# A change to a kernel

A Trainium2 kernel in Tile. Each change is traced through the code before it is run; then its result is given, and at the end why.

## The kernel

This version passes the check below.

~~~python
import math
from contextlib import ExitStack
import concourse.bass as bass
import concourse.tile as tile
from concourse import mybir
from concourse.masks import make_identity
from concourse._compat import with_exitstack
F32 = mybir.dt.float32
BF16 = mybir.dt.bfloat16
AF = mybir.ActivationFunctionType
ALU = mybir.AluOpType
AX = mybir.AxisListType
PSUM = bass.MemoryType.PSUM
DRAM = bass.MemoryType.DRAM
P = 128
BLK = 16
EPS = 1e-5
TINY = 1e-12
DOWN = 1.0 - 2.0**-23
UP = 1.0 + 2.0**-23
STEEP = 0.47 * math.log(2.0)
LEAST = math.log(1.05 * 2.0**22)
SLOW = 1e-20
LONG = 1e30
T = 512
SG = 4
D4 = P // SG
NQ = P // D4
NG = 4
FB = 256
SPLIT = 10
END_Y = 2
PROJECTED = 43
QUIET = 9
ENOUGH = 2.0
MOST = 6.0
TAIL = 12
def blocks(ap):
    return ap.rearrange("p (n b) -> p n b", b=BLK)
def spread(scale, n):
    return scale.unsqueeze(2).to_broadcast([P, n, BLK])
def step_of(nc, pool, v, K, steep, name, bufs=1):
    m = pool.tile([P, K], BF16, tag="qm", name=f"qm_{name}", bufs=bufs)
    nc.scalar.activation(m, v, AF.Abs)
    nc.scalar.activation(m, m, AF.Exp, bias=steep, scale=STEEP)
    return m
def quantize(nc, pool, p_small, x, K, steep, name):
    n = K // BLK
    small = p_small.tile([P, 3, n], F32, tag="ah", name=f"qp_{name}")
    top, sc, rs = small[:, 0, :], small[:, 1, :], small[:, 2, :]
    nc.vector.tensor_reduce(top, blocks(x), AX.X, ALU.max, apply_absolute_value=True)
    nc.vector.tensor_scalar(sc, top, 1.0 / 6.0, TINY, ALU.mult, ALU.max)
    scs = pool.tile([P, n], F32, tag="qs", name=f"qs_{name}")
    nc.vector.tensor_copy(scs, sc)
    nc.vector.reciprocal(rs, sc)
    nc.vector.tensor_scalar(rs, rs, DOWN, None, ALU.mult)
    v = pool.tile([P, K], F32, tag="qv", name=f"qv_{name}")
    nc.vector.tensor_tensor(blocks(v), blocks(x), spread(rs, n), ALU.mult)
    m = step_of(nc, pool, v, K, steep, name, 2)
    nc.gpsimd.tensor_tensor(v, v, m, ALU.add)
    nc.gpsimd.tensor_tensor(v, v, m, ALU.subtract)
    nc.gpsimd.tensor_tensor(blocks(v), blocks(v), spread(scs, n), ALU.mult)
    return v
class Net:
    def __init__(self, tc, ctx, x, W_in, conv_w, conv_b, W_x, A_log, D_param, dt_bias, W_out,
                 w_gate, w_up, w_down, out):
        self.tc, self.nc = tc, tc.nc
        nc = self.nc
        B, L, self.DM = x.shape
        self.x = x.rearrange("b l h -> (b l) h")
        self.out = out.rearrange("b l h -> (b l) h")
        self.DI, self.DS = A_log.shape
        self.FF = w_gate.shape[0]
        self.KM, self.J, self.KF = self.DM // P, self.DI // P, self.FF // P
        self.NS = 2 * self.DS + 1
        self.H0 = conv_w.shape[2] - 1
        self.steps = L // T
        self.n = B * L // T
        self.TT = T // P
        J, DS, DM = self.J, self.DS, self.DM
        dram = ctx.enter_context(tc.tile_pool(name="scratch", bufs=1, space=DRAM))
        self.dpool = ctx.enter_context(tc.tile_pool(name="md", bufs=2, space=DRAM))
        cpool = ctx.enter_context(tc.tile_pool(name="mc", bufs=1))
        self.pool = ctx.enter_context(tc.tile_pool(name="mp", bufs=2))
        self.p_a = ctx.enter_context(tc.tile_pool(name="p_a", bufs=2, space=PSUM))
        self.p_y = ctx.enter_context(tc.tile_pool(name="p_y", bufs=1, space=PSUM))
        self.p_mm = ctx.enter_context(tc.tile_pool(name="p_mm", bufs=3, space=PSUM))
        def scratch(name, shape):
            return dram.tile(shape, F32, tag=name, name=name)
        n = range(self.n)
        self.xnT_d = [scratch(f"xnT{c}", [P, self.KM, T]) for c in n]
        self.xqT_d = [scratch(f"xqT{c}", [P, self.KM, T]) for c in n]
        self.hT_d = [scratch(f"hT{c}", [P, self.KF, T]) for c in n]
        self.r_d = [scratch(f"rd{t}", [P, DM]) for t in range(self.n * self.TT)]
        self.r_seen = set()
        self.pieces = [(f, min(FB, self.FF - f)) for f in range(0, self.FF, FB)]
        self.gu_d = [
            scratch(f"gu{i}", [P, 2, self.KM, w]) for i, (_, w) in enumerate(self.pieces)
        ]
        self.dT_d = scratch("dT", [P, self.KF, DM])
        self.weights_of = (w_gate, w_up, w_down)
        ident = cpool.tile([P, P], F32, tag="ident", name="ident")
        make_identity(nc, ident)
        self.ident = ident
        self.eps = cpool.tile([P, 1], F32, tag="eps", name="eps")
        nc.vector.memset(self.eps, EPS)
        self.steep = cpool.tile([P, 1], F32, tag="steep", name="steep")
        nc.vector.memset(self.steep, LEAST)
        self.Wx = cpool.tile([P, J, self.NS], F32, tag="Wx", name="Wx")
        nc.scalar.dma_start(self.Wx, W_x.rearrange("(j p) n -> p j n", p=P))
        self.Wout = cpool.tile([P, J, DM], F32, tag="Wout", name="Wout")
        nc.scalar.dma_start(self.Wout, W_out.rearrange("(j p) m -> p j m", p=P))
        self.cw = cpool.tile([P, J, self.H0 + 1], F32, tag="cw", name="cw")
        nc.scalar.dma_start(self.cw, conv_w.rearrange("(j p) o c -> p j (o c)", p=P))
        vecs = []
        for name, v in (("cb", conv_b), ("dtb", dt_bias), ("Dp", D_param)):
            vt = cpool.tile([P, J], F32, tag=name, name=name)
            nc.scalar.dma_start(vt, v.rearrange("(j p) -> p j", p=P))
            vecs.append(vt)
        self.cb, self.dtb, Dp = vecs
        self.A = cpool.tile([P, J * NQ, NG], F32, tag="A", name="A")
        self.state = cpool.tile([P, J * NQ, NG], F32, tag="state", name="state")
        A_all = self.pool.tile([P, J * NQ, DS], F32, tag="z", name="A_all", bufs=1)
        for s in range(SG):
            rows = slice(s * D4, (s + 1) * D4)
            nc.scalar.dma_start(A_all[rows], A_log.rearrange("(g d) n -> d g n", d=D4))
            nc.scalar.activation(
                self.A[rows],
                A_all[rows].rearrange("d g (q s) -> d g q s", s=SG)[:, :, :, s],
                AF.Exp,
            )
        nc.vector.tensor_scalar(self.A, self.A, -1.0, -SLOW, ALU.mult, ALU.min)
        self.long = cpool.tile([P, NQ // 2], F32, tag="long", name="long")
        nc.vector.memset(self.long, LONG)
        self.over = cpool.tile([P, J, self.H0], F32, tag="over", name="over")
        self.summed = cpool.tile([P, D4], F32, tag="summed", name="summed")
        nc.vector.tensor_tensor(self.summed, ident[:, :D4], ident[:, D4 : 2 * D4], ALU.add)
        for s in range(2, SG):
            nc.vector.tensor_tensor(
                self.summed, self.summed, ident[:, s * D4 : (s + 1) * D4], ALU.add
            )
        self.Dd = cpool.tile([P, J, P], F32, tag="Dd", name="Dd")
        for j in range(J):
            nc.vector.tensor_scalar(self.Dd[:, j, :], ident, Dp[:, j : j + 1], None, ALU.mult)
        self.Win_v = W_in.rearrange("(k p) n -> p k n", p=P)
    def transposed(self, pp, src, n, name):
        nc = self.nc
        st = pp.tile([P, 8, P], F32, tag="st", name=f"st_{name}")
        for k0 in range(0, n, 4):
            kn = min(4, n - k0)
            pt = self.p_mm.tile([P, 4, P], F32, tag="mm", name=f"pt_{name}_{k0}")
            for k in range(kn):
                nc.tensor.transpose(pt[:, k, :], src[:, (k0 + k) * P : (k0 + k + 1) * P], self.ident)
            nc.scalar.copy(st[:, k0 : k0 + kn, :], pt[:, :kn, :])
        return st
    def prepare_gate_up(self, pp, g, r0):
        nc = self.nc
        w = self.weights_of[g]
        rn = min(2, self.KF - r0)
        wt = pp.tile([P, 2, self.DM], F32, tag="wt", name=f"wt_{g}_{r0}")
        nc.sync.dma_start(
            wt[:, :rn, :], w[r0 * P : (r0 + rn) * P, :].rearrange("(r p) k -> p r k", p=P)
        )
        flat = wt[:, :rn, :].rearrange("p r k -> p (r k)")
        wq = quantize(nc, pp, self.p_a, flat, rn * self.DM, self.steep, f"w{g}_{r0}")
        st = self.transposed(pp, wq, rn * self.KM, f"{g}_{r0}")
        for r in range(rn):
            f, o = divmod((r0 + r) * P, FB)
            nc.sync.dma_start(
                self.gu_d[f][:, g, :, o : o + P], st[:, r * self.KM : (r + 1) * self.KM, :]
            )
    def prepare_down(self, pp, r, k0):
        nc = self.nc
        kn = min(8, self.KF - k0)
        wt = pp.tile([P, 2 * self.DM], F32, tag="wt", name=f"wt_d_{r}_{k0}")
        nc.sync.dma_start(
            wt[:, : kn * P], self.weights_of[2][r * P : (r + 1) * P, k0 * P : (k0 + kn) * P]
        )
        wq = quantize(nc, pp, self.p_a, wt[:, : kn * P], kn * P, self.steep, f"wd_{r}_{k0}")
        st = self.transposed(pp, wq, kn, f"d_{r}_{k0}")
        nc.sync.dma_start(self.dT_d[:, k0 : k0 + kn, r * P : (r + 1) * P], st[:, :kn, :])
    def normalize(self, pp, c, half):
        nc = self.nc
        G = self.TT // 2
        H = self.DM
        name = f"{c}_{half}"
        t0 = c * T + half * G * P
        xg = pp.tile([P, G, H], F32, tag="wt", name=f"xg_{name}")
        nc.sync.dma_start(xg, self.x[t0 : t0 + G * P, :].rearrange("(i p) h -> p i h", p=P))
        stats = pp.tile([P, G, 6], F32, tag="stat", name=f"stat_{name}")
        mv = pp.tile([P, G, 2], F32, tag="mv", name=f"mv_{name}")
        for i in range(G):
            nc.vector.bn_stats(stats[:, i, :], xg[:, i, :])
            nc.vector.bn_aggr(mv[:, i, :], stats[:, i, :])
        var = mv[:, :, 1]
        rstd = pp.tile([P, G], F32, tag="rstd", name=f"rstd_{name}")
        nc.scalar.activation(rstd, var, AF.Sqrt, bias=self.eps)
        nc.vector.reciprocal(rstd, rstd)
        err = pp.tile([P, G], F32, tag="err", name=f"err_{name}")
        nc.vector.tensor_tensor(err, rstd, rstd, ALU.mult)
        nc.vector.scalar_tensor_tensor(err, var, EPS, err, ALU.add, ALU.mult)
        nc.vector.tensor_scalar(err, err, -0.5, 1.5, ALU.mult, ALU.add)
        nc.vector.tensor_tensor(rstd, rstd, err, ALU.mult)
        xn = pp.tile([P, G, H], F32, tag="wa", name=f"xn_{name}")
        for i in range(G):
            nc.vector.tensor_scalar(
                xn[:, i, :], xg[:, i, :], mv[:, i, 0:1], rstd[:, i : i + 1],
                ALU.subtract, ALU.mult,
            )
        flat = xn.rearrange("p i h -> p (i h)")
        xq = quantize(nc, pp, self.p_a, flat, G * H, self.steep, f"x{name}")
        for src, dst in ((flat, self.xnT_d), (xq, self.xqT_d)):
            st = self.transposed(pp, src, G * self.KM, f"{dst[c].name}_{half}")
            for i in range(G):
                o = (half * G + i) * P
                nc.sync.dma_start(
                    dst[c][:, :, o : o + P], st[:, i * self.KM : (i + 1) * self.KM, :]
                )
    def later(self, n, work, bank=None, key=None, act=0.0):
        self.due.setdefault(self.now + n, []).append((work, bank, key, act))
        if not self.timed:
            self.issue()
    def issue(self):
        used, kept = 0.0, []
        while self.due.get(self.now):
            item = work, bank, key, act = self.due[self.now].pop(0)
            if key in [i[2] for i in kept] or (act and used >= ENOUGH and self.timed):
                kept.append(item)
                continue
            used += act
            work()
            for b in bank or ():
                b[1] = False
        self.due.pop(self.now, None)
        if kept:
            self.due[self.now + 1] = kept + self.due.get(self.now + 1, [])
        if not self.timed and self.due:
            self.now = min(self.due)
            self.issue()
    def bank(self, shape, name):
        assert self.room()
        b = [self.p_mm.tile(shape, F32, tag="mm", name=name), True]
        self.banks.append(b)
        return b
    def room(self, whose=None):
        return whose in self.partly or len(self.banks) < 3 or not self.banks[-3][1]
    def part(self, whose, us):
        self.partly.add(whose)
        yield us
        self.partly.remove(whose)
    def begin(self, c):
        nc = self.nc
        s = Step()
        s.c, s.first, s.last = c, c % self.steps == 0, c % self.steps == self.steps - 1
        s.xT = self.pool.tile([P, self.KM, T], F32, tag="xT", name=f"xT_{c}", bufs=1)
        nc.sync.dma_start(s.xT, self.xnT_d[c])
        s.xc = self.pool.tile([P, self.J, T], F32, tag="xc", name=f"xc_{c}", bufs=1)
        s.z, s.xz_d, s.dd_d, s.reps = {}, [None] * self.J, [None] * self.J, [None] * self.J
        s.B, s.C, s.active, s.convolved = [None] * NG, [None] * NG, 0, 0
        s.carry = [None] * self.J
        return s
    def weights(self, s, j, off, name):
        w = self.pool.tile([P, self.KM, P], F32, tag="w", name=f"w{name}_{s.c}_{j}", bufs=3)
        self.nc.sync.dma_start(w, self.Win_v[:, :, off + j * P : off + (j + 1) * P])
        return w
    def project_x(self, s, j, w):
        nc, c, H0 = self.nc, s.c, self.H0
        b = self.bank([P, T], f"px_{c}_{j}")
        px = b[0]
        for k in range(self.KM):
            nc.tensor.matmul(
                px, w[:, k, :], s.xT[:, k, :], start=(k == 0), stop=(k == self.KM - 1)
            )
        def convolve():
            ca = s.xc[:, j, :]
            nc.scalar.activation(
                ca, px, AF.Identity, bias=self.cb[:, j : j + 1], scale=self.cw[:, j, H0 : H0 + 1]
            )
            taps = []
            for k in range(H0):
                if k % 2 == 0:
                    tile_ = self.pool.tile([P, 2, T], F32, tag="dd", name=f"taps_{c}_{j}_{k}")
                taps.append(tile_[:, k % 2, :])
                nc.scalar.activation(taps[k], px, AF.Copy, scale=self.cw[:, j, k : k + 1])
            def add():
                over = self.over[:, j, :]
                tt = nc.gpsimd.tensor_tensor
                for k in range(H0):
                    tt(ca[:, H0 - k :], ca[:, H0 - k :], taps[k][:, : T - H0 + k], ALU.add)
                if not s.first:
                    tt(ca[:, :H0], ca[:, :H0], over, ALU.add)
                if not s.last:
                    nc.gpsimd.tensor_copy(over, taps[0][:, T - H0 :])
                    for k in range(1, H0):
                        tt(over[:, : H0 - k], over[:, : H0 - k], taps[k][:, T - H0 + k :], ALU.add)
                s.convolved += 1
            self.later(1, add, key="a")
        self.later(1, convolve, [b], "a", 2.8)
    def project_z(self, s, j, w):
        nc, c = self.nc, s.c
        h, i = divmod(j, 2)
        b = self.bank([P, T], f"pz_{c}_{j}")
        for k in range(self.KM):
            nc.tensor.matmul(
                b[0], w[:, k, :], s.xT[:, k, :], start=(k == 0), stop=(k == self.KM - 1)
            )
        def copy():
            if i == 0:
                s.z[h] = self.pool.tile([P, 2, T], F32, tag="z", name=f"z_{c}_{h}", bufs=1)
            nc.scalar.copy(s.z[h][:, i, :], b[0])
        self.later(1, copy, [b], "a", 0.6)
    def silus(self, s, h):
        nc = self.nc
        if s.convolved < 2 * (h + 1):
            self.later(1, lambda: self.silus(s, h), None, "a", 4.7)
            return
        xs, z = s.xc[:, 2 * h : 2 * h + 2, :], s.z[h]
        nc.scalar.activation(xs, xs, AF.Silu)
        nc.scalar.activation(z, z, AF.Silu)
        def store():
            for i, j in enumerate((2 * h, 2 * h + 1)):
                d = self.dpool.tile([P, 2, T], F32, tag=f"xz{j}", name=f"xz_{s.c}_{j}")
                nc.sync.dma_start(d[:, 0, :], s.xc[:, j, :])
                nc.sync.dma_start(d[:, 1, :], z[:, i, :])
                s.xz_d[j] = d
        s.active += 1
        self.later(1, store, key="a")
    def parameters(self, s):
        nc, c = self.nc, s.c
        b = self.bank([P, T], f"ps_{c}")
        ps = b[0]
        for j in range(self.J):
            nc.tensor.matmul(
                ps[: self.NS, :], self.Wx[:, j, :], s.xc[:, j, :],
                start=(j == 0), stop=(j == self.J - 1),
            )
            if j == 3:
                yield from self.part("ahead", 3.5)
        def store():
            ssm = self.pool.tile([P, T], F32, tag="row", name=f"ssm_{c}", bufs=1)
            nc.scalar.copy(ssm[: self.NS, :], ps[: self.NS, :])
            s.ssm_d = self.dpool.tile([self.NS, T], F32, tag="ssm_d", name=f"ssm_d_{c}")
            nc.sync.dma_start(s.ssm_d, ssm[: self.NS, :])
        def row():
            s.row = self.pool.tile([P, T], F32, tag="row", name=f"row_{c}", bufs=1)
            nc.sync.dma_start(
                s.row, s.ssm_d[2 * self.DS : self.NS, :].to_broadcast([P, T])
            )
        self.later(1, store, [b], "a", 0.6)
        self.later(2, row, key="a")
        for h in range(self.J // 2):
            self.later(4 + 3 * h, lambda h=h: self.steps_of(s, h), None, "a", 4.0)
    def fetch_bc(self, s, name, q):
        t = self.pool.tile([P, T], F32, tag=f"{name}{q}", name=f"{name}{q}_{s.c}", bufs=1)
        for i in range(SG):
            r = (self.DS if name == "C" else 0) + q * SG + i
            self.nc.sync.dma_start(
                t[i * D4 : (i + 1) * D4, :], s.ssm_d[r : r + 1, :].to_broadcast([D4, T])
            )
        (s.C if name == "C" else s.B)[q] = t
    def steps_of(self, s, h):
        nc, c = self.nc, s.c
        dds = []
        for j in (2 * h, 2 * h + 1):
            dd = self.pool.tile([P, 2, T], F32, tag="dd", name=f"dd_{c}_{j}")
            nc.scalar.activation(dd[:, 0, :], s.row, AF.Softplus, bias=self.dtb[:, j : j + 1])
            dds.append(dd)
        def rest():
            for j, dd in zip((2 * h, 2 * h + 1), dds):
                nc.gpsimd.tensor_tensor(dd[:, 1, :], dd[:, 0, :], s.xc[:, j, :], ALU.mult)
                d = self.dpool.tile([P, 2, T], F32, tag=f"ddd{j}", name=f"ddd_{c}_{j}")
                nc.sync.dma_start(d, dd)
                s.dd_d[j] = d
        self.later(1, rest, key="a")
    def fetch(self, s, j, n):
        if n == 0:
            s.reps[j] = self.pool.tile([P, NQ, 2, T], F32, tag="rep", name=f"rep_{s.c}_{j}")
        self.nc.sync.dma_start(
            s.reps[j][n * D4 : (n + 1) * D4], s.dd_d[j].rearrange("(g d) o t -> d g o t", d=D4)
        )
    def separate(self, s, j):
        nc = self.nc
        if not s.first:
            v = s.carry[j] = self.pool.tile(
                [P, NQ // 2, NG], F32, tag="carry", name=f"carry_{s.c}_{j}"
            )
            for i in range(NQ // 2):
                nc.scalar.activation(
                    v[:, i, :], self.A[:, j * NQ + 2 * i + 1, :], AF.Exp,
                    scale=s.reps[j][:, 2 * i + 1, 0, 0:1],
                )
        nc.scalar.copy(s.reps[j][:, 1::2, 0, 0], self.long)
    def ahead(self, s):
        ws = [self.weights(s, 0, 0, "x"), self.weights(s, 0, self.DI, "z"),
              self.weights(s, 1, 0, "x")]
        yield 0.0
        for j in range(self.J):
            self.project_x(s, j, ws[0])
            if j + 1 < self.J:
                ws.append(self.weights(s, j + 1, self.DI, "z"))
            yield 3.5
            self.project_z(s, j, ws[1])
            del ws[:2]
            if j + 2 < self.J:
                ws.append(self.weights(s, j + 2, 0, "x"))
            if j % 2:
                self.later(3, lambda h=j // 2: self.silus(s, h), None, "a", 4.7)
            yield 3.5
        while s.active < self.J // 2:
            yield 0.0
        yield from self.parameters(s)
        yield 3.5
    def make_u(self, s, j, q, h):
        u = self.pool.tile([P, 2, T], F32, tag="u", name=f"u_{s.c}_{j}_{q}_{h}", bufs=3)
        self.nc.gpsimd.tensor_tensor(
            u, s.reps[j][:, h : h + 2, 1, :], s.B[q].unsqueeze(1).to_broadcast([P, 2, T]), ALU.mult
        )
        self.us.append(u)
    def make_a(self, s, j, q, h):
        nc = self.nc
        if q == h == 0:
            self.separate(s, j)
        ah = self.p_a.tile([P, 2, T], F32, tag="ah", name=f"ah_{s.c}_{j}_{q}_{h}")
        for i in range(2):
            g = j * NQ + h + i
            nc.scalar.activation(
                ah[:, i, :], s.reps[j][:, h + i, 0, :], AF.Exp, scale=self.A[:, g, q : q + 1]
            )
        if not s.first:
            first = self.us[len(self.ahs)][:, 1, 0:1]
            nc.scalar.activation(
                first, self.state[:, j * NQ + h + 1, q : q + 1], AF.Identity, bias=first,
                scale=s.carry[j][:, h // 2, q : q + 1],
            )
        self.ahs.append(ah)
    def scan(self, s, j, q, h):
        nc = self.nc
        ah, u = self.ahs.pop(0), self.us.pop(0)
        g = j * NQ + h
        a = ah.rearrange("p i t -> p (i t)")
        nc.vector.tensor_tensor_scan(
            a, a, u.rearrange("p i t -> p (i t)"),
            0.0 if s.first else self.state[:, g, q : q + 1], ALU.mult, ALU.add,
        )
        if not s.last:
            nc.vector.tensor_copy(self.state[:, g : g + 2, q], ah[:, :, T - 1])
        hc = self.pool.tile([P, 2, T], F32, tag="hc", name=f"hc_{s.c}_{j}_{q}_{h}", bufs=4)
        nc.vector.tensor_tensor(hc, ah, s.C[q].unsqueeze(1).to_broadcast([P, 2, T]), ALU.mult)
        s.hcs.append(hc)
    def sum_states(self, s, j, q):
        nc, c = self.nc, s.c
        hcs = [s.hcs.pop(0) for _ in range(2)]
        if q == 0:
            s.py = self.p_y.tile([P, T], F32, tag="py", name=f"py_{c}_{j}")
            nc.tensor.matmul(s.py, self.Dd[:, j, :], s.xcr, start=True, stop=False)
        for i in range(NQ):
            nc.tensor.matmul(
                s.py[i * D4 : (i + 1) * D4, :], self.summed, hcs[i // 2][:, i % 2, :],
                start=False, stop=(q == NG - 1),
            )
        if q == 0 and j + 1 < self.J:
            self.later(1, lambda: self.fetch_x(s, j + 1))
        if q == NG - 1:
            self.later(1, lambda: self.gate(s, j))
    def fetch_x(self, s, j):
        s.xcr = self.pool.tile([P, T], F32, tag="xcr", name=f"xcr_{s.c}_{j}", bufs=1)
        self.nc.sync.dma_start(s.xcr, s.xz_d[j][:, 0, :])
    def fetch_z(self, s, j):
        s.zr = self.pool.tile([P, T], F32, tag="zr", name=f"zr_{s.c}_{j}", bufs=1)
        self.nc.sync.dma_start(s.zr, s.xz_d[j][:, 1, :])
    def gate(self, s, j):
        if j == 0:
            s.y = self.pool.tile([P, self.J, T], F32, tag="y", name=f"y_{s.c}", bufs=1)
        self.nc.vector.tensor_tensor(s.y[:, j, :], s.py, s.zr, ALU.mult)
        if j + 1 < self.J:
            self.later(1, lambda: self.fetch_z(s, j + 1))
    def rest(self, pool, t):
        seen = t in self.r_seen
        r = pool.tile([P, self.DM], F32, tag="r", name=f"r_{t}_{seen}")
        self.nc.sync.dma_start(r, self.r_d[t] if seen else self.x[t * P : (t + 1) * P, :])
        return r
    def add(self, t, r, b):
        nc = self.nc
        tok = slice(t * P, (t + 1) * P)
        seen = t in self.r_seen
        self.r_seen.add(t)
        self.later(1, lambda: nc.vector.tensor_tensor(r, r, b[0], ALU.add), [b], t)
        self.later(2, lambda: nc.sync.dma_start(self.out[tok, :] if seen else self.r_d[t], r), key=t)
    def finish(self, s):
        nc = self.nc
        rs = [self.rest(self.pool, s.c * self.TT)]
        yield 0.0
        for i in range(self.TT):
            t = s.c * self.TT + i
            if i:
                rs.append(self.rest(self.pool, t))
            b = self.bank([P, self.DM], f"po_{t}")
            for j in range(self.J):
                nc.tensor.matmul(
                    b[0], s.y[:, j, i * P : (i + 1) * P], self.Wout[:, j, :],
                    start=(j == 0), stop=(j == self.J - 1),
                )
                if j == 3:
                    yield from self.part("finish", 3.6)
            self.add(t, rs[i], b)
            yield 3.6
    def gate_up(self, fp, chunks):
        nc = self.nc
        order = [(c, n) for c in chunks for n in range(len(self.pieces))]
        xq = {}
        loads = []
        full, stored = [], []
        def load_x(c, pair):
            xq[pair] = fp.tile([P, self.KM, T // 2], F32, tag=f"xq{pair}", name=f"xq_{c}_{pair}",
                               bufs=1)
            nc.sync.dma_start(xq[pair], self.xqT_d[c][:, :, pair * T // 2 : (pair + 1) * T // 2])
        def load(c, n, g):
            w = fp.tile(
                [P, self.KM, self.pieces[n][1]], F32, tag="gu", name=f"w{'gu'[g]}_{c}_{n}", bufs=3
            )
            nc.sync.dma_start(w, self.gu_d[n][:, g])
            loads.append(w)
        def matmuls(c, n, w, g, pair):
            width = self.pieces[n][1]
            b = self.bank([P, 2, width], f"p{'gu'[g]}_{c}_{n}_{pair}")
            for i in range(2):
                for k in range(self.KM):
                    nc.tensor.matmul(
                        b[0][:, i, :], xq[pair][:, k, i * P : (i + 1) * P], w[:, k, :],
                        start=(k == 0), stop=(k == self.KM - 1),
                    )
            return b
        def silus(c, n, h, pg):
            h.append(fp.tile(
                [P, self.TT, self.pieces[n][1]], F32, tag="h", name=f"h_{c}_{n}", bufs=3
            ))
            for pair in range(2):
                nc.scalar.activation(h[0][:, 2 * pair : 2 * pair + 2, :], pg[pair][0], AF.Silu)
        def times(h, pair, b):
            rows = h[0][:, 2 * pair : 2 * pair + 2, :]
            nc.vector.tensor_tensor(rows, rows, b[0], ALU.mult)
        def scales(c, n, h, pu):
            K = self.TT * self.pieces[n][1]
            blk = K // BLK
            flat = h[0].rearrange("p i f -> p (i f)")
            top, up = pu[:, 0, :blk], pu[:, 1, :blk]
            nc.vector.tensor_reduce(top, blocks(flat), AX.X, ALU.max, apply_absolute_value=True)
            sc = fp.tile([P, blk], F32, tag="sc", name=f"sc_{c}_{n}")
            nc.vector.tensor_scalar(sc, top, 1.0 / 6.0, TINY, ALU.mult, ALU.max)
            nc.vector.tensor_scalar(up, sc, UP, None, ALU.mult)
            nc.vector.reciprocal(top, up)
            v = flat
            m = []
            tt = nc.gpsimd.tensor_tensor
            nc.vector.tensor_tensor(blocks(v), blocks(flat), spread(top, blk), ALU.mult)
            self.later(1, lambda: m.append(step_of(nc, fp, v, K, self.steep, f"{c}_{n}")), None, "g", 2.1)
            self.later(2, lambda: tt(v, v, m[0], ALU.add), key="g")
            self.later(3, lambda: tt(v, v, m[0], ALU.subtract), key="g")
            self.later(4, lambda: tt(blocks(v), blocks(v), spread(sc, blk), ALU.mult), key="g")
            self.later(4, lambda: full.append((c, n, v)), key="g")
        def put(c, n, hq):
            width = self.pieces[n][1]
            hv = hq.rearrange("p (i f) -> p i f", f=width)
            stored.append(n)
            st = fp.tile([P, FB // P, T], F32, tag="hT", name=f"hT_{c}_{n}", bufs=1)
            k0 = self.pieces[n][0] // P
            nb = width // P
            for d in range(nb):
                b = self.bank([P, T], f"pth_{c}_{n}_{d}")
                for i in range(self.TT):
                    nc.tensor.transpose(
                        b[0][:, i * P : (i + 1) * P], hv[:, i, d * P : (d + 1) * P], self.ident
                    )
                self.later(1, lambda d=d, b=b: nc.scalar.copy(st[:, d, :], b[0]), [b], "g", 0.6)
                if d == nb - 1:
                    self.later(2, lambda: nc.sync.dma_start(
                        self.hT_d[c][:, k0 : k0 + nb, :], st[:, :nb, :]
                    ), key="g")
                yield 0.6
        for pair in range(2):
            load_x(order[0][0], pair)
        load(*order[0], 0)
        for i, (c, n) in enumerate(order):
            while i - len(stored) == 3:
                if full:
                    yield from put(*full.pop(0))
                else:
                    yield 0.0
            load(c, n, 1)
            wg, wu = loads[0], loads[1]
            if i + 1 < len(order):
                load(*order[i + 1], 0)
            pg, h = [], []
            for pair in range(2):
                pg.append(matmuls(c, n, wg, 0, pair))
                self.hold = pair == 0
                if pair:
                    self.later(
                        1, lambda c=c, n=n, h=h, pg=pg: silus(c, n, h, pg), pg, "g", 3.8
                    )
                yield 3.6 * self.pieces[n][1] / FB
            if full:
                yield from put(*full.pop(0))
            for pair in range(2):
                while not self.room():
                    yield 0.0
                b = matmuls(c, n, wu, 1, pair)
                if pair == 0:
                    self.later(1, lambda h=h, b=b: times(h, 0, b), [b], "g")
                else:
                    self.later(1, lambda h=h, b=b: times(h, 1, b), None, "g")
                    self.later(1, lambda c=c, n=n, h=h, b=b: scales(c, n, h, b[0]), [b], "g")
                if n == len(self.pieces) - 1 and i + 1 < len(order):
                    load_x(order[i + 1][0], pair)
                yield 3.6 * self.pieces[n][1] / FB
            del loads[:2]
            if full and n == len(self.pieces) - 1:
                yield from put(*full.pop(0))
        while full or self.due:
            if full:
                yield from put(*full.pop(0))
            else:
                yield 0.0
    def downs(self, fp, dT, tiles):
        nc = self.nc
        hs = []
        def load(t):
            c, i = divmod(t, self.TT)
            h = fp.tile([P, self.KF, P], F32, tag="hTr", name=f"hTr_{t}")
            nc.sync.dma_start(h, self.hT_d[c][:, :, i * P : (i + 1) * P])
            hs.append(h)
        load(tiles[0])
        for i, t in enumerate(tiles):
            if i + 1 < len(tiles):
                load(tiles[i + 1])
            h = hs.pop(0)
            r = self.rest(fp, t)
            b = self.bank([P, self.DM], f"pod_{t}")
            for k in range(self.KF):
                nc.tensor.matmul(
                    b[0], h[:, k, :], dT[:, k, :], start=(k == 0), stop=(k == self.KF - 1)
                )
                if k in (3, 7):
                    yield from self.part("other", 3.6)
            self.add(t, r, b)
            yield 2.8
    def run(self):
        tc, nc, n = self.tc, self.nc, self.n
        KF = self.KF
        self.due, self.now, self.timed, self.banks, self.hold = {}, 0, False, [], False
        self.partly = set()
        self.us, self.ahs, self.step = [], [], {}
        with tc.tile_pool(name="prep", bufs=2) as pp:
            for half in range(2):
                self.normalize(pp, 0, half)
            s = self.step[0] = self.begin(0)
            first = self.ahead(s)
            work = [lambda g=g, r=r: self.prepare_gate_up(pp, g, r)
                    for r in range(0, KF, 2) for g in range(2)]
            work += [lambda r=r, k=k: self.prepare_down(pp, r, k)
                     for r in range(self.KM) for k in range(0, KF, 8)]
            work += [lambda c=c, h=h: self.normalize(pp, c, h)
                     for c in range(1, n) for h in range(2)]
            for w in work:
                w()
                next(first, None)
            for _ in first:
                pass
            for q in range(NG):
                self.fetch_bc(s, "B", q)
                self.fetch_bc(s, "C", q)
            for i in range(SG):
                self.fetch(s, 0, i)
            self.fetch_x(s, 0)
        self.timed = True
        pairs = [(c, j, q, h) for c in range(n) for j in range(self.J) for q in range(NG)
                 for h in range(0, NQ, 2)]
        per = len(pairs) // n
        costs = [sum(14.4 * w / FB + 0.6 * (w // P) for _, w in self.pieces) * n, 10.0 * n * self.TT]
        with ExitStack() as ffn:
            fp = ffn.enter_context(tc.tile_pool(name="ff", bufs=2))
            with tc.manual_schedule():
                self.make_u(s, *pairs[0][1:])
                self.make_u(s, *pairs[1][1:])
                self.make_a(s, *pairs[0][1:])
                self.sweep(pairs, range(SPLIT * per), self.gate_up(fp, range(n)), costs[0])
        with ExitStack() as ffn:
            fp = ffn.enter_context(tc.tile_pool(name="fd", bufs=2))
            dT = fp.tile([P, KF, self.DM], F32, tag="dT", name="dT", bufs=1)
            nc.sync.dma_start(dT, self.dT_d)
            tiles = [c * self.TT + i for c in [*range(SPLIT, n), *range(SPLIT)]
                     for i in range(self.TT)]
            with tc.manual_schedule():
                self.sweep(
                    pairs, range(SPLIT * per, n * per), self.downs(fp, dT, tiles), costs[1]
                )
                last = self.step[n - 1]
                self.sum_states(last, self.J - 1, NG - 1)
                self.advance()
                self.advance()
                for _ in self.finish(last):
                    self.advance()
                while self.due:
                    self.advance()
    def advance(self):
        self.issue()
        self.now += 1
    def sweep(self, pairs, now, others, cost):
        per = len(pairs) // self.n
        sums = NG * self.J * 1.1 + self.J * 0.9
        left = cost + len(now) // per * (29.0 + 64.0 + sums)
        slots = len(now) - TAIL
        credit = 0.0
        for g in now:
            c, j, q, h = pairs[g]
            s, k = self.step[c], g % per
            if k == 0:
                s.hcs = []
                if c + 1 < self.n:
                    self.step[c + 1] = self.begin(c + 1)
                ends = self.finish(self.step[c - 1]) if c else iter([0.0])
                next(ends)
                nexts = self.ahead(self.step[c + 1]) if c + 1 < self.n else iter(())
                put = ended = 0.0
            self.fetches(c, k)
            if g + 2 < len(pairs):
                self.make_u(self.step[pairs[g + 2][0]], *pairs[g + 2][1:])
            if g + 1 < len(pairs):
                self.make_a(self.step[pairs[g + 1][0]], *pairs[g + 1][1:])
            self.scan(s, j, q, h)
            self.issue()
            done = left
            credit = min(credit + max(left, 0.0) / max(slots, 1), MOST)
            slots -= 1
            summed = h == 0 and g
            if summed:
                pc, pj, pq, _ = pairs[g - 1]
                left -= 1.1 if pq else 2.0
                if pq == NG - 1:
                    self.sum_states(self.step[pc], pj, pq)
            if k == QUIET - 5 and c + 1 < self.n:
                next(nexts)
            if k == QUIET:
                assert next(ends, None) is None
            due = 29.0 * (k - END_Y + 1) / (QUIET - END_Y) if END_Y <= k < QUIET and c else 0.0
            while left > done - credit or ended < due:
                if self.hold or "other" in self.partly:
                    of, d = others, "other"
                elif END_Y <= k < QUIET and c:
                    of, d = ends, "finish"
                elif k >= QUIET and put < 64.0 * (k - QUIET + 1) / (PROJECTED - QUIET):
                    of, d = nexts, "ahead"
                else:
                    of, d = others, "other"
                if not self.room(d):
                    break
                d = next(of, 0.0)
                if of is ends:
                    ended += d
                if d == 0.0 and of is nexts:
                    d = next(others, 0.0) if self.room("other") else 0.0
                elif of is nexts:
                    put += d
                left -= d
                if d == 0.0:
                    break
            credit -= done - left
            if summed and pq < NG - 1:
                self.sum_states(self.step[pc], pj, pq)
            self.now += 1
        more = True
        while more:
            if self.room("other"):
                more = next(others, None) is not None
            self.advance()
    def fetches(self, c, k):
        s, nxt = self.step[c], self.step.get(c + 1)
        j, i = k // 8 + 1, k % 8
        if i < SG:
            if j < self.J:
                self.fetch(s, j, i)
            elif nxt is not None:
                self.fetch(nxt, 0, i)
        if k == 0 and c:
            self.fetch_bc(s, "C", NG - 1)
        if k == END_Y:
            self.fetch_z(s, 0)
        if nxt is not None and j == self.J:
            if i == 4:
                self.fetch_x(nxt, 0)
            if i % 2:
                self.fetch_bc(nxt, "B", i // 2)
            elif i:
                self.fetch_bc(nxt, "C", i // 2 - 1)
class Step:
    pass
@with_exitstack
def mamba_ffn_kernel(
    ctx: ExitStack,
    tc: tile.TileContext,
    x: bass.AP,
    W_in: bass.AP,
    conv_w: bass.AP,
    conv_b: bass.AP,
    W_x: bass.AP,
    A_log: bass.AP,
    D_param: bass.AP,
    dt_bias: bass.AP,
    W_out: bass.AP,
    w_gate: bass.AP,
    w_up: bass.AP,
    w_down: bass.AP,
    out: bass.AP,
):
    Net(
        tc, ctx, x, W_in, conv_w, conv_b, W_x, A_log, D_param, dt_bias, W_out, w_gate, w_up,
        w_down, out,
    ).run()
_INS = [
    "L0_attn_x", "L0_attn_W_in", "L0_attn_conv_w", "L0_attn_conv_b", "L0_attn_W_x",
    "L0_attn_A_log", "L0_attn_D_param", "L0_attn_dt_bias", "L0_attn_W_out",
    "L0_ffn_w_gate", "L0_ffn_w_up", "L0_ffn_w_down",
]
def kernel(**inputs):
    import numpy as _np
    import concourse.bacc as _bacc
    import concourse.tile as _tile
    from concourse import mybir as _mybir
    from concourse.bass_utils import run_bass_kernel_spmd as _run
    nc = _bacc.Bacc("TRN2", target_bir_lowering=False, num_devices=1)
    arrays, args = {}, []
    for name in _INS:
        a = _np.ascontiguousarray(inputs[name])
        arrays[f"in_{name}_dram"] = a
        args.append(
            nc.dram_tensor(
                f"in_{name}_dram", a.shape, _mybir.dt.from_np(a.dtype), kind="ExternalInput"
            ).ap()
        )
    args.append(
        nc.dram_tensor(
            "out_0_dram", inputs["L0_attn_x"].shape, _mybir.dt.float32, kind="ExternalOutput"
        ).ap()
    )
    with _tile.TileContext(nc) as tc:
        mamba_ffn_kernel(tc, *args)
    r = _run(nc, [arrays], core_ids=[0])
    return r.results[0]["out_0_dram"]
~~~

## The check

Each version is built for the chip and then run in the instruction-level simulator with its race detector on. The run must end, and the outputs must be finite and agree with the reference within bounds. A version can fail by a data race, a semaphore race, a deadlock, NaN or inf, wrong values, a read of memory that it has not written, or a refusal by the build. The simulator fills memory that was never written with NaN and refuses most reads of bytes that still belong to an earlier tile. Tile gives a tile its slot at its first write; tiles of one tag take their slots in the order in which the code first writes them, while other ready work may be reordered; a deadlock over slots is found when the kernel is built.

## Change 1, to the kernel above

~~~diff
--- before.py
+++ after.py
@@ -117,7 +117,7 @@
             vt = cpool.tile([P, J], F32, tag=name, name=name)
             nc.scalar.dma_start(vt, v.rearrange("(j p) -> p j", p=P))
             vecs.append(vt)
-        self.cb, self.dtb, Dp = vecs
+        self.cb, self.dtb, self.Dp = vecs
         self.A = cpool.tile([P, J * NQ, NG], F32, tag="A", name="A")
         self.state = cpool.tile([P, J * NQ, NG], F32, tag="state", name="state")
         A_all = self.pool.tile([P, J * NQ, DS], F32, tag="z", name="A_all", bufs=1)
@@ -139,9 +139,6 @@
             nc.vector.tensor_tensor(
                 self.summed, self.summed, ident[:, s * D4 : (s + 1) * D4], ALU.add
             )
-        self.Dd = cpool.tile([P, J, P], F32, tag="Dd", name="Dd")
-        for j in range(J):
-            nc.vector.tensor_scalar(self.Dd[:, j, :], ident, Dp[:, j : j + 1], None, ALU.mult)
         self.Win_v = W_in.rearrange("(k p) n -> p k n", p=P)
     def transposed(self, pp, src, n, name):
         nc = self.nc
@@ -452,28 +449,26 @@
         hcs = [s.hcs.pop(0) for _ in range(2)]
         if q == 0:
             s.py = self.p_y.tile([P, T], F32, tag="py", name=f"py_{c}_{j}")
-            nc.tensor.matmul(s.py, self.Dd[:, j, :], s.xcr, start=True, stop=False)
         for i in range(NQ):
             nc.tensor.matmul(
                 s.py[i * D4 : (i + 1) * D4, :], self.summed, hcs[i // 2][:, i % 2, :],
-                start=False, stop=(q == NG - 1),
-            )
-        if q == 0 and j + 1 < self.J:
-            self.later(1, lambda: self.fetch_x(s, j + 1))
+                start=(q == 0), stop=(q == NG - 1),
+            )
         if q == NG - 1:
             self.later(1, lambda: self.gate(s, j))
-    def fetch_x(self, s, j):
-        s.xcr = self.pool.tile([P, T], F32, tag="xcr", name=f"xcr_{s.c}_{j}", bufs=1)
-        self.nc.sync.dma_start(s.xcr, s.xz_d[j][:, 0, :])
-    def fetch_z(self, s, j):
-        s.zr = self.pool.tile([P, T], F32, tag="zr", name=f"zr_{s.c}_{j}", bufs=1)
-        self.nc.sync.dma_start(s.zr, s.xz_d[j][:, 1, :])
+    def fetch_xz(self, s, j):
+        for i, name in enumerate("xz"):
+            v = self.pool.tile([P, T], F32, tag=f"{name}r", name=f"{name}r_{s.c}_{j}", bufs=1)
+            self.nc.sync.dma_start(v, s.xz_d[j][:, i, :])
+            setattr(s, f"{name}r", v)
     def gate(self, s, j):
         if j == 0:
             s.y = self.pool.tile([P, self.J, T], F32, tag="y", name=f"y_{s.c}", bufs=1)
-        self.nc.vector.tensor_tensor(s.y[:, j, :], s.py, s.zr, ALU.mult)
+        v = self.nc.vector
+        v.scalar_tensor_tensor(s.py, s.xr, self.Dp[:, j : j + 1], s.py, ALU.mult, ALU.add)
+        v.tensor_tensor(s.y[:, j, :], s.py, s.zr, ALU.mult)
         if j + 1 < self.J:
-            self.later(1, lambda: self.fetch_z(s, j + 1))
+            self.later(1, lambda: self.fetch_xz(s, j + 1))
     def rest(self, pool, t):
         seen = t in self.r_seen
         r = pool.tile([P, self.DM], F32, tag="r", name=f"r_{t}_{seen}")
@@ -548,16 +543,17 @@
             sc = fp.tile([P, blk], F32, tag="sc", name=f"sc_{c}_{n}")
             nc.vector.tensor_scalar(sc, top, 1.0 / 6.0, TINY, ALU.mult, ALU.max)
             nc.vector.tensor_scalar(up, sc, UP, None, ALU.mult)
-            nc.vector.reciprocal(top, up)
+            rs = fp.tile([P, blk], F32, tag="rs", name=f"rs_{c}_{n}")
+            nc.vector.reciprocal(rs, up)
             v = flat
             m = []
             tt = nc.gpsimd.tensor_tensor
-            nc.vector.tensor_tensor(blocks(v), blocks(flat), spread(top, blk), ALU.mult)
-            self.later(1, lambda: m.append(step_of(nc, fp, v, K, self.steep, f"{c}_{n}")), None, "g", 2.1)
-            self.later(2, lambda: tt(v, v, m[0], ALU.add), key="g")
-            self.later(3, lambda: tt(v, v, m[0], ALU.subtract), key="g")
-            self.later(4, lambda: tt(blocks(v), blocks(v), spread(sc, blk), ALU.mult), key="g")
-            self.later(4, lambda: full.append((c, n, v)), key="g")
+            self.later(1, lambda: tt(blocks(v), blocks(flat), spread(rs, blk), ALU.mult), key="g")
+            self.later(2, lambda: m.append(step_of(nc, fp, v, K, self.steep, f"{c}_{n}")), None, "g", 2.1)
+            self.later(3, lambda: tt(v, v, m[0], ALU.add), key="g")
+            self.later(4, lambda: tt(v, v, m[0], ALU.subtract), key="g")
+            self.later(5, lambda: tt(blocks(v), blocks(v), spread(sc, blk), ALU.mult), key="g")
+            self.later(5, lambda: full.append((c, n, v)), key="g")
         def put(c, n, hq):
             width = self.pieces[n][1]
             hv = hq.rearrange("p (i f) -> p i f", f=width)
@@ -671,7 +667,6 @@
                 self.fetch_bc(s, "C", q)
             for i in range(SG):
                 self.fetch(s, 0, i)
-            self.fetch_x(s, 0)
         self.timed = True
         pairs = [(c, j, q, h) for c in range(n) for j in range(self.J) for q in range(NG)
                  for h in range(0, NQ, 2)]
@@ -707,7 +702,7 @@
         self.now += 1
     def sweep(self, pairs, now, others, cost):
         per = len(pairs) // self.n
-        sums = NG * self.J * 1.1 + self.J * 0.9
+        sums = NG * self.J * 1.1
         left = cost + len(now) // per * (29.0 + 64.0 + sums)
         slots = len(now) - TAIL
         credit = 0.0
@@ -735,7 +730,7 @@
             summed = h == 0 and g
             if summed:
                 pc, pj, pq, _ = pairs[g - 1]
-                left -= 1.1 if pq else 2.0
+                left -= 1.1
                 if pq == NG - 1:
                     self.sum_states(self.step[pc], pj, pq)
             if k == QUIET - 5 and c + 1 < self.n:
@@ -784,10 +779,8 @@
         if k == 0 and c:
             self.fetch_bc(s, "C", NG - 1)
         if k == END_Y:
-            self.fetch_z(s, 0)
+            self.fetch_xz(s, 0)
         if nxt is not None and j == self.J:
-            if i == 4:
-                self.fetch_x(nxt, 0)
             if i % 2:
                 self.fetch_bc(nxt, "B", i // 2)
             elif i:
~~~

### Trace

**1. Hunks, in order.**
- `self.Dp` replaces local `Dp`, a [P, J] column set in `cpool`.
- The `Dd` tile and its build loop go.
- `sum_states` loses the `Dd` matmul. The four `summed` matmuls get `start=(q == 0)`, and the `fetch_x` chain goes.
- `fetch_xz` loads tags `xr` and `zr`, bufs=1 each.
- `gate` adds a `scalar_tensor_tensor` on `s.py`, then the product with `zr`.
- `scales` writes the reciprocal to a new SBUF tile `rs` (2 bufs). The multiply moves to GpSimd at +1, and later stages move to +2..+5.
- The prep `fetch_x(s, 0)` goes, `sums` and the charge per sum change, and `fetches` calls `fetch_xz` at `END_Y`.

**2. Names.** Does anything still use `Dp`, `Dd`, `xcr`, `fetch_x` or `fetch_z`? `Dp` was read only by the removed loop; the other uses are all in removed lines. `setattr(s, f"{name}r", v)` makes `s.xr` and `s.zr`, the names `gate` reads.

**3. Accumulation start.** `s.py` is [128, 512] fp32, one bank. At q=0, matmul i writes partitions 32i..32i+31 with start set. The Trainium skill's PSUM page says such a matmul clears the bits of its bank only on the quadrants it writes. So i=1 clears quadrant 1 and leaves quadrant 0 alone. At q=1, 2, 3 each quadrant has start=False and set bits, so it adds. Each quadrant receives exactly one matmul per q, so no second start wipes a partial sum. Every partition is overwritten at q=0, so nothing stale or unwritten is read.

**4. The D term.** `scalar_tensor_tensor(s.py, s.xr, self.Dp[:, j:j+1], s.py, mult, add)` gives xr·D + py. The argument order matches the existing `err` call. Row p of `Dp[:, j]` is channel jP+p, row p of `xz_d[j][:, 0, :]` is the same channel, and `py` row 32i+d is channel 32i+d of block j. Operands: one PSUM tensor input, one SBUF tensor, an SBUF scalar and a 4-byte PSUM output, all starting at partition 0. That is legal for VectorE. The in-place form covers identical elements.

**5. Who fills `xr` before `gate`?** Eight pairs per j (NG=4, two h values).
- j=0: `fetch_xz(s, 0)` at k=2. The sum of q=3 runs at k=8 and the gate at k=9.
- j=1: `later(1, ...)` from that gate fetches at k=10, its gate is at k=17.
- Last, taking J=8: gate(6) at k=57, fetch at 58, gate(7) at k=1 of the next chunk. The next `fetch_xz(·, 0)` is at k=2.

With one slot per tag, each new write comes after the previous gate in code order, so no slot cycle arises. In chunk 0, `xz_d[0]` was stored during prep. The final chunk has `sum_states`, two `advance()` calls and then `finish`; the second `advance` issues gate(7).

**6. `py` single slot.** After gate(j) at k=8(j+1)+1, q=0 of j+1 is summed at k=8(j+1)+2. Its first write therefore follows the last read. The vector write of `py` also precedes the new start matmul, on a tile whose dependencies are tracked.

**7. DRAM tiles.** `xz{j}` is a tag in a DRAM pool, and each chunk makes its own tile. Chunk c's block 7 is read at k=58 of c, while chunk c+1 stores into its own tile. Chunk c+2 stores during c+1, after that read.

**8. GpSimd multiply.** Could it touch PSUM? `top` and `up` live in the bank `pu`, but the multiply now reads `rs`, `fp.tile(..., tag="rs")`, in SBUF. `v` is `h`, also SBUF. The vector engine reads `up` inside `scales`, before `b[1] = False`. Each Q7 core works on its own partitions in consecutive elementwise operations, so no stale cross-core read arises. The value is the same product by 1/(sc·UP).

**9. Slot life of `sc`, `rs`, `qm`.** With scales(n) at slot t, `rs` is last read at t+1. `sc`, two buffers, is now last read at t+5. Could scales(n+2) be issued first, giving a slot deadlock? The sizes are not printed. The parts at k 3 and 7 and the widths suggest FF near 1408, five pieces of 256 and one of 128. The tightest pair of pieces then costs 7.2+14.4 plus puts, about 23 to 24. With 16 chunks the allowance is roughly (1373+1282)/628 = 4.2 per slot. `MOST` caps the saved credit at 6, and about 22 at most fits in four slots before the sums' charge. So scales(n+2) falls at t+5 or later. At equality the read was appended earlier, and `key="g"` holds later items of that key behind any postponed one. The mask `qm`, one buffer, is written at t+2 and read at t+3 and t+4; its span is unchanged, and scales(n+1) at t+2 would put its mask after the queued subtract.

**10. `h` and `hT`.** `h` has three buffers. `while i - len(stored) == 3` waits for a put, however late `full` fills, and `while full or self.due` keeps the generator alive for +5. `hT` has one: its DMA is at +2 while a following put's first copy is at +1, so two puts in one slot could cycle. A mid-piece put has at least two other banks between it and the next put; where there are exactly two, `banks[-3]` is the earlier put's bank, unreleased until the next slot. After an end-of-chunk put, i−len(stored) is at most 2, so the waiting loop does not follow it at once. In the closing loop each advance makes one `next`, putting the DMA ahead of the copy.

**11. Pacing asserts.** Does `assert next(ends, None) is None` at k=9 survive the smaller `sums`? `ended < due` with due=29 at k=8 against 8·3.6=28.8 still drives `finish` to exhaustion, whatever `left` is. Bank room there depends on `po` banks released one slot later. In `sweep`, `bank()` is entered after a room check on each resumption.

**12. Space.** `Dd` (about 4 KiB) leaves, `xcr` becomes `xr` at equal size, and `rs` adds about 512 bytes. The total falls.

**13. Weighing.** No certain fault was found. The riskiest new access is `sc` held until +5 in two buffers, closed by the credit cap and `key="g"`, though it rests on estimated sizes. The next is the four partial starts in one bank, closed by the per-quadrant clearing rule. The forecast is a pass.

Verdict before the run: it passes the check (chance of passing: 86 in 100).

### Result

The version deadlocked.

~~~text
DeadlockException: Deadlock detected!
Tile z_7_2_15500 (needed by I-15501, InstTensorCopy from kernel.py::307) is waiting for a slot of tag 'z' of pool 'mp' (bufs=1); all of that tag's slots are held by z_7_1_15277.
Tile pu_10_2_1_15518 (needed by I-15519, InstMatmult from kernel.py::523) is waiting for a slot of tag 'mm' of pool 'p_mm' (bufs=3); all of that tag's slots are held by pth_10_0_1_15455, px_7_5_15511, pz_7_4_15448.
If the tiles on a line above must be live at the same time, raise bufs= for their tag or give some of them another tag.
  line 838, in kernel: with _tile.TileContext(nc) as tc:
~~~

## Trying a fix

The first line is `project_z`'s copy: `z_7_2` needs the only `z` slot, held by `z_7_1` until pair 1's `store` has read it. The second is `gate_up`'s matmul for `pu_10_2_1`: `pz_7_4` waits for that copy, and `pth_10_0_1` for a ScalarE copy, likely queued behind it. `issue` puts `kept` before a `store` that `silus` has just appended, so a postponed z copy can precede it. A hidden-layer DMA waiting for the `pth_10_0_1` copy, ahead of `store` on the sync queue, then closes the cycle. The change's later `step_of` and smaller `sums` likely moved these slots together. A repair must let a copy run before the previous pair's store. A second `z` buffer does so without moving work; `A_all` shares the tag.

~~~diff
--- before.py
+++ after.py
@@ -121,5 +121,5 @@
         self.A = cpool.tile([P, J * NQ, NG], F32, tag="A", name="A")
         self.state = cpool.tile([P, J * NQ, NG], F32, tag="state", name="state")
-        A_all = self.pool.tile([P, J * NQ, DS], F32, tag="z", name="A_all", bufs=1)
+        A_all = self.pool.tile([P, J * NQ, DS], F32, tag="z", name="A_all", bufs=2)
         for s in range(SG):
             rows = slice(s * D4, (s + 1) * D4)
@@ -304,5 +304,5 @@
         def copy():
             if i == 0:
-                s.z[h] = self.pool.tile([P, 2, T], F32, tag="z", name=f"z_{c}_{h}", bufs=1)
+                s.z[h] = self.pool.tile([P, 2, T], F32, tag="z", name=f"z_{c}_{h}", bufs=2)
             nc.scalar.copy(s.z[h][:, i, :], b[0])
         self.later(1, copy, [b], "a", 0.6)
~~~

The z copy of pair h now needs only the store of pair h-2, issued several slots earlier, so ScalarE moves on and frees both banks. The code order stays as it was. The second slot costs 4 KiB per partition, about what `Dd` gave back; with `rs` the total is likely some 206 KiB of about 208. The remaining risks are that space and another inversion by `kept`, such as the taps in `dd`, in a later chunk. A pass is more likely than not. Chance of passing: 72 in 100.

The patched version passed the check.

The pass confirms that a second `z` buffer removes this deadlock; the patched version was not run on a chip. The buffer cures the fault by giving up space, and `kept` can still overtake a `store`. The try says "A repair must let a copy run before the previous pair's store", but a repair could also hold the copy until that store is issued. The blocking DMA and the space total are guesses: neither the engines' queues at the deadlock nor the tensor sizes are printed. The use of `z_7_1` that the copy passed may also have been the `Silu` of a re-queued `silus`, which would then stand behind the copy on ScalarE. The two `dd` buffers of the taps, whose `add` is queued in the same way, are another place to check.

## Why change 1 failed

The argument takes the code order inside `manual_schedule` as the order of each engine's queue. With one buffer in a tag, a new tile's first write must stand after the last use of the earlier tile, or nothing on the way to that use may wait for the write. The rule follows from the slot rule stated with the check and from `issue`. The kernel before the change had the same lines. What protected it was its timing, in which no z copy passed an outstanding use in a way that closed a cycle.

On a chip. The build stops while the instructions are being ordered, so no program exists and nothing reaches a chip.

The trace in hindsight. No step visited `silus`, `copy` and `store` under key `"a"`. Steps 8 to 10 followed the moved quantization. Yet `used += act` and `ENOUGH` are shared by both keys, so shifting `step_of` by a slot can change which `"a"` items are kept. Step 9's use of `key="g"` is not what failed, since the read of `sc` is queued ahead of the later `scales`. Under key `"a"` the test gives no such guard: it covers items already kept, while a re-queued `silus` or a `store` queued from inside `work()` lands behind a kept copy. Step 11 checked pacing for `finish` alone, and step 13 ranked `sc` as the main risk and wrongly forecast a pass.

The code showed the gap: `tag="z"` had `bufs=1`, nothing in `copy` tested that the previous half was stored, and `silus` re-queued itself. Step 12's count of freed space mattered in another way, since it is about the room that the second `z` buffer takes in the patched version. Steps 2 to 4 on the D term agree with the code.

To carry over. When a change moves charged work or alters pacing in a hand-ordered queue, trace every key sharing that budget. For each tag, check every kept first write that can pass a re-queued or newly queued last use of the tile whose slot it takes: nothing on the way to that use may wait for the write.
